# A change to a kernel

A Trainium2 kernel in raw Bass. Each change is traced through the code before it is run; then its result is given, and at the end why.

## The inputs

The reference program's inputs, by name, type and shape:

~~~text
x: float32 [12500, 16]
src: int32 [412500]
dst: int32 [412500]
edge_attr_8: float32 [412500, 8]
edge_weight: float32 [412500]
L0_gnn_W1: float32 [32, 16]
L0_gnn_b1: float32 [32]
L0_gnn_W2: float32 [16, 32]
L0_gnn_b2: float32 [16]
L1_gnn_node_enc_w0: float32 [16, 64]
L1_gnn_node_enc_b0: float32 [64]
L1_gnn_node_enc_w1: float32 [64, 64]
L1_gnn_node_enc_b1: float32 [64]
L1_gnn_node_enc_g: float32 [64]
L1_gnn_node_enc_beta: float32 [64]
L1_gnn_edge_enc_w0: float32 [8, 64]
L1_gnn_edge_enc_b0: float32 [64]
L1_gnn_edge_enc_w1: float32 [64, 64]
L1_gnn_edge_enc_b1: float32 [64]
L1_gnn_edge_enc_g: float32 [64]
L1_gnn_edge_enc_beta: float32 [64]
L1_gnn_edge_blk_w0: float32 [2, 192, 64]
L1_gnn_edge_blk_b0: float32 [2, 64]
L1_gnn_edge_blk_w1: float32 [2, 64, 64]
L1_gnn_edge_blk_b1: float32 [2, 64]
L1_gnn_edge_blk_g: float32 [2, 64]
L1_gnn_edge_blk_beta: float32 [2, 64]
L1_gnn_node_blk_w0: float32 [2, 128, 64]
L1_gnn_node_blk_b0: float32 [2, 64]
L1_gnn_node_blk_w1: float32 [2, 64, 64]
L1_gnn_node_blk_b1: float32 [2, 64]
L1_gnn_node_blk_g: float32 [2, 64]
L1_gnn_node_blk_beta: float32 [2, 64]
L1_gnn_dec_w0: float32 [64, 64]
L1_gnn_dec_b0: float32 [64]
L1_gnn_dec_w1: float32 [64, 16]
L1_gnn_dec_b1: float32 [16]
~~~

## The kernel

This version passes the check below. Parts that the changes do not touch are left out, as marked.

~~~python
import concourse.bass as bass
from concourse import mybir
from contextlib import ExitStack
F32, I32, BF16 = mybir.dt.float32, mybir.dt.int32, mybir.dt.bfloat16
ACT = mybir.ActivationFunctionType
ALU = mybir.AluOpType
AX = mybir.AxisListType
N = 12500
E = 412500
C = 98
NP = 128 * C
G = 8
NIT = 404
NT = NIT * G
NB = 26
NTL = NT - (NB - 1) * 128
EPS = 1e-5
# ... lines 18 to 26 left out
class Flow:
    def __init__(self, nc, kept):
        self.nc, self.kept = nc, kept
        self.q = {e: [] for e in ENGINES}
    def count(self, name, by):
        sem, n = self.kept[name] if name in self.kept else (self.kept["ctx"].enter_context(self.nc.semaphore(f"f_{name}")), 0)
        self.kept[name] = (sem, n + by)
        return self.kept[name]
    def op(self, e, fn, *toks):
        tok = self.count(e, 1)
        self.q[e].append((toks, fn, tok[0], 1))
        return tok
    def dma(self, e, name, fn, *toks):
        tok = self.count("d_" + name, 16)
        self.q[e].append((toks, fn, tok[0], 16))
        return tok
    def wait(self, e, *toks):
        self.q[e].append((toks, None, None, 0))
    def emit(self, e, eng):
        seen = {}
        for toks, fn, sem, inc in self.q[e]:
            for s, v in toks:
                if seen.get(s.name, 0) < v:
                    eng.wait_ge(s, v)
                    seen[s.name] = v
            if fn is not None:
                fn(eng).then_inc(sem, inc)
    def run(self, warm):
        def prog(e):
            def go(eng):
                if e == "scalar":
                    warm(eng)
                self.emit(e, eng)
            return go
        in_block(self.nc, {e: prog(e) for e in ENGINES if self.q[e]})
def bc(ap, shape):
    return ap.to_broadcast(shape)
def build(nc, a, out):
    ctx = ExitStack()
    with ctx:
        def sbuf(c, name, shape, dt=F32):
            return c.enter_context(nc.sbuf_tensor(name, shape, dt))
        def dram(name, shape, dt=F32):
            return nc.dram_tensor(name, shape, dt, kind="Internal").ap()
# ... lines 71 to 77 stand in the diff
        same_d = dram("same_d", (NT,))
        chain_d = dram("chain_d", (NT,))
        xs_d = dram("xs_d", (NP, 16))
        ys_d = dram("ys_d", (NP, 16))
# ... lines 82 to 86 left out
        ps = [ctx.enter_context(nc.psum_tensor(f"ps{i}", [128, 512], F32)) for i in range(6)]
        psw = ctx.enter_context(nc.psum_tensor("psw", [128, 1024], F32))
        ident = sbuf(ctx, "ident", [128, 128])
        iow = sbuf(ctx, "iow", [128, 128])
        iop = sbuf(ctx, "iop", [128, 1])
        ones = sbuf(ctx, "ones", [1, 128])
        wrm = sbuf(ctx, "wrm", [128, 2])
        dlT = sbuf(ctx, "dlT", [128, NT])
        gidx = sbuf(ctx, "gidx", [128, C], I32)
        lidx = sbuf(ctx, "lidx", [128, NB], I32)
# ... lines 97 to 99 left out
        cnt = sbuf(ctx, "cnt", [128, C])
        e_w1 = [sbuf(ctx, f"e_w1_{i}", [128, 128]) for i in range(3)]
        e_b1 = [sbuf(ctx, f"e_b1_{i}", [3, 512], BF16) for i in range(3)]
        ones3 = sbuf(ctx, "ones3", [3, 128], BF16)
        e_w0 = sbuf(ctx, "e_w0", [16, 128])
# ... lines 105 to 115 stand in the diff
        e_g = [sbuf(ctx, f"e_g{i}", [128, 64]) for i in range(3)]
        e_be = [sbuf(ctx, f"e_be{i}", [128, 64]) for i in range(3)]
        d_w0 = sbuf(ctx, "d_w0", [64, 64])
        d_w1 = sbuf(ctx, "d_w1", [64, 16])
        d_b1 = sbuf(ctx, "d_b1", [1, 16])
        g_w1 = sbuf(ctx, "g_w1", [16, 32])
        g_b1 = sbuf(ctx, "g_b1", [32, 1])
        g_w2 = sbuf(ctx, "g_w2", [32, 16])
        g_b2 = sbuf(ctx, "g_b2", [128, 16])
        def warm(eng):
            eng.activation(wrm[:, 1:2], wrm[:, 0:1], ACT.Silu)
        def newton(eng, y, v, t, m):
            eng.tensor_scalar(t.bitcast(I32), v.bitcast(I32), 1, None, ALU.arith_shift_right)
            eng.drain()
            eng.tensor_scalar(y.bitcast(I32), t.bitcast(I32), -1.0, MAGIC, ALU.mult, ALU.add)
            for _ in range(3):
                eng.drain()
                eng.tensor_tensor(t, y, y, ALU.mult)
                eng.drain()
                eng.scalar_tensor_tensor(out=m, in0=t, scalar=-0.5, in1=v, op0=ALU.mult, op1=ALU.mult)
                eng.drain()
                last = eng.scalar_tensor_tensor(out=y, in0=m, scalar=1.5, in1=y, op0=ALU.add, op1=ALU.mult)
            return last
        with ExitStack() as c:
            f = Flow(nc, kept)
            wsem = "w"
            def load(dst, src, *toks):
                return f.dma("sync", wsem, lambda eng: eng.dma_start(dst, src), *toks)
# ... lines 144 to 307 left out
            load(g_b2[:, :], a["L0_gnn_b2"].partition_broadcast(128))
            tw = load(xf[:, :, :], a["x"].rearrange("(p c) f -> p c f", p=128))
            def bdiag(dst, src, tok):
# ... lines 311 to 316 stand in the diff
                t = f.op("vector", lambda e, i=i: e.tensor_scalar(mm[i][:, :], mm[i][:, :], 1.0 / 64, None, ALU.mult), t)
                t2 = f.op("vector", lambda e, i=i: e.tensor_scalar(mb[i][:, :], mb[i][:, :], 1.0 / 64, None, ALU.mult), t2)
                if i < 3:
# ... lines 320 to 348 stand in the diff
                bdiag(zw[i], zt, t)
            f.wait("sync", kept["d_st"], kept["d_w"])
            f.run(lambda eng: None)
# ... lines 352 to 361 left out
        def done(eng, sem, j, off):
            v = j - (off - 1)
            if not isinstance(v, int) or v > 0:
                eng.wait_ge(sem, v)
# ... lines 366 to 371 left out
            eng.sem_inc(sem, 1)
        iow8 = bc(iow[:, :].rearrange("p (o e) -> p o e", o=1), [128, G, 128])
        def onehot(eng, P, j):
# ... lines 375 to 409 stand in the diff
        def edge_loop(tag, FG, table, seg_d, mlp=None, attr=False, expand=False, zsrc=(), zws=(), zout=None, ew2=None):
            L_GA = 2 if expand else 3
            FS = (64 if mlp else 0) + (FG if ew2 is not None else 0)
            FM = FS - FG if ew2 is not None else 64
            SP_ = 128 if FS == 80 else FS
            seg_rows = seg_d.rearrange("w t f -> w (t f)")
            with ExitStack() as c:
                def many(name, shape, dt=F32, n=2):
                    return [sbuf(c, f"{tag}_{name}{b}", shape, dt) for b in range(n)]
                def sem(name):
                    return c.enter_context(nc.semaphore(f"{tag}_{name}"))
# ... lines 421 to 425 left out
                R = many("R", [128, G, FS])
# ... lines 427 to 429 left out
                v_p, p_seg, a_seg = sem("vp"), sem("pseg"), sem("aseg")
# ... lines 431 to 437 left out
                if expand:
# ... lines 439 to 442 left out
                    a_pt, a_ab, p_b, v_add = sem("apt"), sem("aab"), sem("pb"), sem("vadd")
# ... lines 444 to 449 left out
                def sp(eng):
                    def step(j, i, b):
# ... lines 452 to 478 left out
                        if stage(j, L_ST):
# ... lines 480 to 482 left out
                            eng.dma_start(seg_rows[:, bass.ds((j - L_ST) * (G * FS), G * FS)], sg[k][:, :]).then_inc(s_so[k], 16)
# ... lines 484 to 540 left out
                def act(eng):
                    warm(eng)
                    def step(j, i, b):
# ... lines 544 to 553 left out
                        if stage(j, L_PT) and expand:
                            done(eng, a_ab, j, L_PT)
                            done(eng, p_b, j, L_PT + 2)
                            eng.activation(Pt[(b - L_PT) % 2][:, :], ab[:, :], ACT.Relu, bias=1.0, scale=-1.0).then_inc(a_pt, 1)
                        if stage(j, L_PRE) and mlp:
# ... lines 559 to 561 left out
                            if attr:
                                eng.activation(hT[k][:, :], ps[k][:, :], ACT.Silu, bias=e_b0[:, 0:1]).then_inc(a_h, 1)
                            else:
                                eng.activation(hT[k][:, :], ps[k][:, :], ACT.Silu).then_inc(a_h, 1)
                        if stage(j, L_SEG):
# ... lines 567 to 569 left out
                            eng.activation(sg[k][:, :].rearrange("p (t f) -> p t f", t=G),
                                           psw[:, 0:G * SP_].rearrange("p (t f) -> p t f", t=G)[:, :, 0:FS],
                                           ACT.Copy).then_inc(a_seg, 1)
                            if zout is not None:
                                done(eng, p_rt, j, L_SEG)
                                landed(eng, s_ro, 1, i, b, L_SEG + 2)
                                eng.activation(rT[k][:, :], ps[5][:, :], ACT.Copy).then_inc(a_rt, 1)
                    drive(eng, step, L_SEG)
                def pe(eng):
                    def step(j, i, b):
                        if stage(j, L_LN) and mlp:
# ... lines 581 to 586 left out
                            eng.matmul(ps[2 + k][:, :], ones3[:, :], mlp[1][:, :], start=False, stop=True,
                                       skip_group_check=True).then_inc(p_x, 1)
                        if stage(j, L_PRE) and mlp:
# ... lines 590 to 601 left out
                            last.then_inc(p_pre, 1)
                        if stage(j, L_SEG):
# ... lines 604 to 614 left out
                            last.then_inc(p_seg, 1)
                            if zout is not None:
                                done(eng, a_rt, j, L_SEG + 1)
                                for q in range(4):
# ... lines 619 to 621 left out
                                    else:
                                        for h in range(2):
                                            last = eng.matmul(ps[5][64 * h:64 * h + 64, 128 * q:128 * q + 128],
                                                              R[k][:, 2 * q + h, 0:64], ident[:, :], start=True, stop=True)
                                last.then_inc(p_rt, 1)
                        if stage(j, L_EXP) and expand:
# ... lines 628 to 631 left out
                            for s in range(G):
                                t = SLOT_TILE[s]
                                last = eng.matmul(pexp[k][:, 64 * s:64 * s + 64], Pt[k][:, 128 * t:128 * t + 128], Bw[k][:, t, :],
                                                  start=True, stop=True)
# ... lines 636 to 677 stand in the diff
        def b16(v):
            return bc(v[:, :].rearrange("p (c o) -> p c o", o=1), [128, C, 16])
        def norm16(f, x, t1, st, tok):
# ... lines 681 to 685 left out
            t = f.op("vector", lambda e: e.tensor_scalar(st[1][:, :], st[0][:, :], 1.0 / 16, EPS, ALU.mult, ALU.add), t)
            t = f.op("vector", lambda e: newton(e, st[2][:, :], st[1][:, :], st[0][:, :], st[3][:, :]), t)
# ... lines 688 to 717 stand in the diff
                t = f.op("vector", lambda e: e.tensor_tensor(dis[:, :], dis[:, :], y[:, :], ALU.mult), t, tp)
                t = f.op("vector", lambda e: e.tensor_tensor(xs[:, :, :], xf[:, :, :], b16(dis), ALU.mult), t)
                t = f.dma("sync", "o", lambda e: e.dma_start(xs_d.rearrange("(p c) f -> p (c f)", p=128), all16(xs)), t)
                f.wait("sync", t)
                f.run(warm)
# ... lines 723 to 729 stand in the diff
                tmp = sbuf(c, "c1t", [128, C, 64])
                f = Flow(nc, kept)
                gb = bc(e_g[0][:, :].rearrange("p (o f) -> p o f", o=1), [128, C, 64])
                bb = bc(e_be[0][:, :].rearrange("p (o f) -> p o f", o=1), [128, C, 64])
                cb = bc(cnt[:, :].rearrange("p (c o) -> p c o", o=1), [128, C, 64])
                t = f.op("vector", lambda e: e.tensor_tensor(tx[:, :, :], xf[:, :, :], b16(dis), ALU.mult))
# ... lines 736 to 768 stand in the diff
                b2 = bc(g_b2[:, :].rearrange("p (o f) -> p o f", o=1), [128, C, 16])
                t = f.op("vector", lambda e: e.tensor_tensor(agg[:, :, :], agg[:, :, :], ys[:, :, :], ALU.add))
                t = f.op("vector", lambda e: e.tensor_tensor(agg[:, :, :], agg[:, :, :], b16(dis), ALU.mult), t)
                t = f.op("vector", lambda e: e.tensor_tensor(agg[:, :, :], agg[:, :, :], b2, ALU.add), t)
# ... lines 773 to 859 stand in the diff
                    st = [sbuf(c, f"{tag}_st{i}", [128, C]) for i in range(4)]
                    t1 = sbuf(c, f"{tag}_t1", [128, C, 16])
# ... lines 862 to 865 left out
                    t = f.dma("sync", "out", lambda e: e.dma_start(
                        out[full * C:N, :].rearrange("(o c) f -> o (c f)", o=1),
# ... lines 868 to 894 stand in the diff
    from concourse import mybir as _mybir
    from concourse.bass_utils import run_bass_kernel_spmd as _run
# ... lines 897 to 903 left out
    src = padded(v.pop("src"), 0)
    dst = padded(v.pop("dst"), N)
    ew = slots(padded(v.pop("edge_weight"), 0))
    attr = padded(v.pop("edge_attr_8"), 0).reshape(NIT, 2, 4 * 128, 8).transpose(0, 1, 3, 2)
    arr = {}
# ... lines 909 to 911 left out
    base, last = dst[0::128], dst[127::128]
    arr["base_n"], arr["last_n"] = base, last
    arr["base_s"] = base.reshape(NIT, 2, 4).transpose(0, 2, 1).reshape(NT)
# ... lines 915 to 921 stand in the diff
    arr["w1t"], arr["w2t"] = v.pop("L0_gnn_W1").T, v.pop("L0_gnn_W2").T
    arr.update(v)
# ... lines 924 to 933 left out
~~~

## The check

Each version is built for the chip and then run in the instruction-level simulator with its race detector on. The run must end, and the outputs must be finite and agree with the reference within bounds. A version can fail by a data race, a semaphore race, a deadlock, NaN or inf, wrong values, a read of memory that it has not written, or a refusal by the build. The simulator fills memory that was never written with NaN and refuses most reads of bytes that still belong to an earlier tile. The race detector takes semaphore waits and drains, with what follows from them, as order. Queue order serves between TensorE's matmuls and transposes, except in the row-tile case below; on another engine it does not order a compute instruction's write after an earlier compute instruction's read, whatever the distance. It also counts as data races, when nothing orders them, two engines on one PSUM bank and 32-partition quadrant, reads included; two matmuls from different row tiles of one tiling mode into one bank and quadrant; and two Pool instructions in which different Q7 cores both read or both write the same 16 partitions, the cores being counted from each operand's start partition. A wait on an engine's compute instruction covers its earlier compute instructions. Most reads of SBUF or PSUM bytes last written under another tensor's name are refused, padding included.

## Change 1, to the kernel above

~~~diff
--- before.py
+++ after.py
@@ -71,7 +71,7 @@
         kept = {"ctx": ctx}
         dl_d = dram("dl_d", (NT * 128,), BF16)
         gi_d = dram("gi_d", (NP,), I32)
-        seg2_d = dram("seg2_d", (128, NT, 2))
+        seg4_d = dram("seg4_d", (128, NT, 4))
         seg80_d = dram("seg80_d", (128, NT, 80))
         seg16_d = dram("seg16_d", (128, NT, 16))
         seg64_d = dram("seg64_d", (128, NT, 64))
@@ -105,11 +105,11 @@
         e_b0 = sbuf(ctx, "e_b0", [128, 1])
         zw = [sbuf(ctx, f"zw{i}", [128, 128]) for i in range(3)]
         wab = [sbuf(ctx, f"wab{i}", [64, 128]) for i in range(2)]
-        bab = [sbuf(ctx, f"bab{i}", [1, 128]) for i in range(2)]
+        bab = [sbuf(ctx, f"bab{i}", [3, 512], BF16) for i in range(2)]
         n_w0 = sbuf(ctx, "n_w0", [16, 64])
         n_b0 = [sbuf(ctx, f"n_b0_{i}", [64, 1]) for i in range(4)]
         n_w1 = [sbuf(ctx, f"n_w1_{i}", [64, 64]) for i in range(3)]
-        n_b1 = [sbuf(ctx, f"n_b1_{i}", [1, 64]) for i in range(3)]
+        n_b1 = [sbuf(ctx, f"n_b1_{i}", [3, 256], BF16) for i in range(3)]
         nb_w0 = [sbuf(ctx, f"nb_w0_{i}", [128, 64]) for i in range(2)]
         n_g = [sbuf(ctx, f"n_g{i}", [128, 64]) for i in range(3)]
         n_be = [sbuf(ctx, f"n_be{i}", [128, 64]) for i in range(3)]
@@ -311,6 +311,18 @@
                 z = f.op("vector", lambda e: e.memset(dst[:, :], 0.0))
                 f.op("vector", lambda e: e.tensor_copy(dst[0:64, 0:64], src[0:64, :]), tok, z)
                 return f.op("vector", lambda e: e.tensor_copy(dst[64:128, 64:128], src[64:128, :]), tok, z)
+            def parts3(name, dst, rest, W, times, tok):
+                for k in range(3):
+                    part = sbuf(c, f"{name}_p{k}", [1, W * times], BF16)
+                    t = f.op("vector", lambda e, part=part, rest=rest: e.tensor_copy(
+                        part[:, :].rearrange("o (s f) -> o s f", s=times),
+                        bc(rest[:, :].rearrange("o (s f) -> o s f", s=1), [1, times, W])), tok)
+                    f.dma("sync", "st", lambda e, k=k, part=part: e.dma_start(dst[k:k + 1, :], part[:, :]), t)
+                    if k < 2:
+                        left = sbuf(c, f"{name}_r{k}", [1, W])
+                        tok = f.op("vector", lambda e, left=left, rest=rest, part=part: e.tensor_tensor(
+                            left[:, :], rest[:, :], part[:, 0:W], ALU.subtract), t)
+                        rest = left
             for i in range(6):
                 t = f.op("vector", lambda e, i=i: e.reduce_sum(mm[i][:, :], w1t[i][:, :], axis=AX.X), tw)
                 t2 = f.op("vector", lambda e, i=i: e.reduce_sum(mb[i][:, :], b1t[i][:, :], axis=AX.X), tw)
@@ -320,29 +332,21 @@
                     t = f.op("vector", lambda e, i=i: e.tensor_scalar(w1t[i][:, :], w1t[i][:, :], mm[i][:, 0:1], None, ALU.subtract), t)
                     t2 = f.op("vector", lambda e, i=i: e.tensor_scalar(b1t[i][:, :], b1t[i][:, :], mb[i][:, 0:1], None, ALU.subtract), t2)
                     bdiag(e_w1[i], w1t[i], t)
-                    rest = b1t[i]
-                    for k in range(3):
-                        part = sbuf(c, f"b1p{i}_{k}", [1, 512], BF16)
-                        t3 = f.op("vector", lambda e, part=part, rest=rest: e.tensor_copy(
-                            part[:, :].rearrange("o (s f) -> o s f", s=8),
-                            bc(rest[:, :].rearrange("o (s f) -> o s f", s=1), [1, 8, 64])), t2)
-                        f.dma("sync", "st", lambda e, i=i, k=k, part=part: e.dma_start(e_b1[i][k:k + 1, :], part[:, :]), t3)
-                        if k < 2:
-                            left = sbuf(c, f"b1r{i}_{k}", [1, 64])
-                            t2 = f.op("vector", lambda e, left=left, rest=rest, part=part: e.tensor_tensor(
-                                left[:, :], rest[:, :], part[:, 0:64], ALU.subtract), t3)
-                            rest = left
+                    parts3(f"e{i}", e_b1[i], b1t[i], 64, 8, t2)
                 else:
                     f.op("vector", lambda e, i=i: e.tensor_scalar(n_w1[i - 3][:, :], w1t[i][0:64, :], mm[i][0:64, 0:1], None, ALU.subtract), t)
-                    f.op("vector", lambda e, i=i: e.tensor_scalar(n_b1[i - 3][:, :], b1t[i][:, :], mb[i][:, 0:1], None, ALU.subtract), t2)
+                    t2 = f.op("vector", lambda e, i=i: e.tensor_scalar(b1t[i][:, :], b1t[i][:, :], mb[i][:, 0:1], None, ALU.subtract), t2)
+                    parts3(f"n{i}", n_b1[i - 3], b1t[i], 64, 4, t2)
             for s in range(2):
                 pb = ps[4 + s][0:1, 0:64]
                 p = f.op("tensor", lambda e, s=s, pb=pb: e.matmul(pb, bct[0][:, :], w0t[s][0:64, :], start=True, stop=False), tw)
                 if s:
                     p = f.op("tensor", lambda e, s=s, pb=pb: e.matmul(pb, bct[1][:, :], w0t[s][0:64, :], start=False, stop=False), tw)
                 p = f.op("tensor", lambda e, s=s, pb=pb: e.matmul(pb, ones[0:1, 0:1], b0t[s][:, :], start=False, stop=True), tw)
-                z = f.op("vector", lambda e, s=s: e.memset(bab[s][:, :], 0.0))
-                f.op("vector", lambda e, s=s, pb=pb: e.tensor_copy(bab[s][:, 64:128], pb), p, z)
+                both = sbuf(c, f"bab_f{s}", [1, 128])
+                z = f.op("vector", lambda e, both=both: e.memset(both[:, :], 0.0))
+                t = f.op("vector", lambda e, pb=pb, both=both: e.tensor_copy(both[:, 64:128], pb), p, z)
+                parts3(f"b{s}", bab[s], both, 128, 4, t)
             for i, (g, s) in enumerate([(0, 0), (0, 1), (1, 1)]):
                 zt = sbuf(c, f"zt{i}", [128, 64])
                 t = f.op("vector", lambda e, g=g, s=s, zt=zt: e.tensor_scalar(zt[:, :], w0t[s][:, :], gct[g][:, 0:1], None, ALU.mult), tw)
@@ -375,35 +379,37 @@
             return eng.tensor_tensor(P[:, :, :], iow8,
                                      bc(dlT[:, bass.ds(j * G, G)].rearrange("p (s o) -> p s o", o=1), [128, G, 128]),
                                      ALU.is_equal)
-        def degree_loop(ew2):
+        def degree_loop(ew4, segd, dlh, iowh):
+            iow8h = bc(iowh[:, :].rearrange("p (o e) -> p o e", o=1), [128, G, 128])
             with ExitStack() as c:
-                P = [sbuf(c, f"dP{b}", [128, G, 128]) for b in range(2)]
-                segd = sbuf(c, "segd", [128, NT, 2])
+                P = [sbuf(c, f"dP{b}", [128, G, 128], BF16) for b in range(4)]
                 v_p, p_s, a_e, d_s = [c.enter_context(nc.semaphore(f"dg_{n}")) for n in ("p", "s", "e", "d")]
                 def dve(eng):
                     def step(j, i, b):
-                        done(eng, p_s, j, 2)
-                        onehot(eng, P[b % 2], j).then_inc(v_p, 1)
+                        done(eng, p_s, j, 4)
+                        eng.tensor_tensor(P[b][:, :, :], iow8h,
+                                          bc(dlh[:, bass.ds(j * G, G)].rearrange("p (s o) -> p s o", o=1), [128, G, 128]),
+                                          ALU.is_equal).then_inc(v_p, 1)
                     drive(eng, step, 0)
                 def pe(eng):
                     def step(j, i, b):
                         done(eng, v_p, j, 0)
-                        done(eng, a_e, j, 2)
+                        done(eng, a_e, j, 4)
                         for s in range(G):
                             t = SLOT_TILE[s]
-                            last = eng.matmul(ps[b % 2][:, 2 * t:2 * t + 2], P[b % 2][:, s, :],
-                                              ew2[:, bass.ds(j * G + s, 1), :].rearrange("p o f -> p (o f)"), start=True, stop=True)
+                            last = eng.matmul(ps[b][:, 4 * t:4 * t + 4], P[b][:, s, :],
+                                              ew4[:, bass.ds(j * G + s, 1), :].rearrange("p o f -> p (o f)"), start=True, stop=True)
                         last.then_inc(p_s, 1)
                     drive(eng, step, 0)
                 def act(eng):
                     warm(eng)
                     def step(j, i, b):
                         done(eng, p_s, j, 0)
-                        eng.activation(segd[:, bass.ds(j * G, G), :].rearrange("p t f -> p (t f)"), ps[b % 2][:, 0:16],
+                        eng.activation(segd[:, bass.ds(j * G, G), :].rearrange("p t f -> p (t f)"), ps[b][:, 0:4 * G],
                                        ACT.Copy).then_inc(a_e, 1)
                     drive(eng, step, 0)
                     eng.wait_ge(a_e, NIT)
-                    eng.dma_start(seg2_d.rearrange("w t f -> w (t f)"), segd[:, :, :].rearrange("p t f -> p (t f)")).then_inc(d_s, 16)
+                    eng.dma_start(seg4_d.rearrange("w t f -> w (t f)"), segd[:, :, :].rearrange("p t f -> p (t f)")).then_inc(d_s, 16)
                     eng.wait_ge(d_s, 16)
                 in_block(nc, {"vector": dve, "tensor": pe, "scalar": act})
         L_IX, L_DL, L_BW, L_PT, L_EXP, L_ADD, L_Z, L_PRE, L_LN, L_SEG, L_ST = 0, 1, 2, 2, 3, 4, 4, 5, 6, 7, 8
@@ -636,42 +642,56 @@
                             last.then_inc(p_b, 1)
                     drive(eng, step, L_SEG)
                 in_block(nc, {"sync": sp, "gpsimd": pool, "vector": dve, "scalar": act, "tensor": pe})
-        def node_sums(tag, seg_d, FS, agg):
+        SUM_COLS = 20
+        def node_sums(f, c, tag, seg_d, FS, agg, meanwhile=None):
             rows = seg_d.rearrange("w t f -> (w t) f")
+            L = sbuf(c, f"{tag}_L", [128, NB, FS])
+            LT = sbuf(c, f"{tag}_LT", [FS, NB * 128])
+            BT = sbuf(c, f"{tag}_BT", [FS, NT])
+            K = sbuf(c, f"{tag}_K", [FS, NT])
+            tk = f.dma("sync", "k", lambda e: e.dma_start(K[:, :], same_d.partition_broadcast(FS)))
+            for q in range(NB):
+                t = f.dma("gpsimd", "l", lambda e, q=q: e.indirect_dma_start(
+                    out=L[:, q, :], out_offset=None, in_=rows, in_offset=bass.IndirectOffsetOnAxis(ap=lidx[:, q:q + 1], axis=0)))
+            before = some(meanwhile and meanwhile())
+            free = [None] * 6
+            for q in range(NB):
+                k = q % 6
+                p = f.op("tensor", lambda e, q=q, k=k: e.matmul(ps[k][0:FS, 0:128], L[:, q, :], ident[:, :], start=True, stop=True),
+                         t, *([free[k]] if free[k] else []))
+                free[k] = f.op("vector", lambda e, q=q, k=k: e.tensor_copy(LT[:, q * 128:q * 128 + 128], ps[k][0:FS, 0:128]), p)
+            z = f.op("vector", lambda e: e.memset(BT[:, 0:1], 0.0))
+            b = f.op("vector", lambda e: e.tensor_tensor(BT[:, 1:NT], LT[:, 0:NT - 1], K[:, 1:NT], ALU.mult), free[(NB - 1) % 6], tk)
+            tk = f.dma("sync", "k2", lambda e: e.dma_start(K[:, :], chain_d.partition_broadcast(FS)), b)
+            s = f.op("vector", lambda e: e.tensor_tensor_scan(LT[:, 0:NT], K[:, :], BT[:, :], 0.0, ALU.mult, ALU.add), b, z, tk)
+            for q in range(NB):
+                k, n = q % 6, (128 if q < NB - 1 else NTL)
+                p = f.op("tensor", lambda e, q=q, k=k, n=n: e.matmul(ps[k][0:n, 0:FS], LT[:, q * 128:q * 128 + n], ident[0:FS, 0:FS],
+                                                                    start=True, stop=True), s, free[k])
+                free[k] = f.op("vector", lambda e, q=q, k=k, n=n: e.tensor_copy(L[0:n, q, :], ps[k][0:n, 0:FS]), p)
+            end = free[(NB - 1) % 6]
+            t = f.dma("gpsimd", "a", lambda e: e.dma_start(
+                seg_d[0, 0:(NB - 1) * 128, :].rearrange("(q p) f -> p q f", p=128), L[:, 0:NB - 1, :], accum_op=ALU.add), end)
+            t = f.dma("gpsimd", "a", lambda e: e.dma_start(seg_d[0, (NB - 1) * 128:NT, :], L[0:NTL, NB - 1, :], accum_op=ALU.add), end)
+            toks = []
+            for lo in range(0, C, SUM_COLS):
+                for k in range(lo, min(C, lo + SUM_COLS)):
+                    t2 = f.dma("gpsimd", f"n{lo // SUM_COLS}", lambda e, k=k: e.indirect_dma_start(
+                        out=agg[:, k, :], out_offset=None, in_=rows, in_offset=bass.IndirectOffsetOnAxis(ap=gidx[:, k:k + 1], axis=0)), t, *before)
+                toks += [t2] * (min(C, lo + SUM_COLS) - lo)
+            return toks
+        def sums_of(tag, seg_d, FS, agg):
             with ExitStack() as c:
-                L = sbuf(c, f"{tag}_L", [128, NB, FS])
-                LT = sbuf(c, f"{tag}_LT", [FS, NB * 128])
-                BT = sbuf(c, f"{tag}_BT", [FS, NT])
-                K = sbuf(c, f"{tag}_K", [FS, NT])
                 f = Flow(nc, kept)
-                tk = f.dma("sync", "k", lambda e: e.dma_start(K[:, :], same_d.partition_broadcast(FS)))
-                for q in range(NB):
-                    t = f.dma("gpsimd", "l", lambda e, q=q: e.indirect_dma_start(
-                        out=L[:, q, :], out_offset=None, in_=rows, in_offset=bass.IndirectOffsetOnAxis(ap=lidx[:, q:q + 1], axis=0)))
-                free = [None] * 6
-                for q in range(NB):
-                    k = q % 6
-                    p = f.op("tensor", lambda e, q=q, k=k: e.matmul(ps[k][0:FS, 0:128], L[:, q, :], ident[:, :], start=True, stop=True),
-                             t, *([free[k]] if free[k] else []))
-                    free[k] = f.op("vector", lambda e, q=q, k=k: e.tensor_copy(LT[:, q * 128:q * 128 + 128], ps[k][0:FS, 0:128]), p)
-                z = f.op("vector", lambda e: e.memset(BT[:, 0:1], 0.0))
-                b = f.op("vector", lambda e: e.tensor_tensor(BT[:, 1:NT], LT[:, 0:NT - 1], K[:, 1:NT], ALU.mult), free[(NB - 1) % 6], tk)
-                tk = f.dma("sync", "k2", lambda e: e.dma_start(K[:, :], chain_d.partition_broadcast(FS)), b)
-                s = f.op("vector", lambda e: e.tensor_tensor_scan(LT[:, 0:NT], K[:, :], BT[:, :], 0.0, ALU.mult, ALU.add), b, z, tk)
-                for q in range(NB):
-                    k, n = q % 6, (128 if q < NB - 1 else NTL)
-                    p = f.op("tensor", lambda e, q=q, k=k, n=n: e.matmul(ps[k][0:n, 0:FS], LT[:, q * 128:q * 128 + n], ident[0:FS, 0:FS],
-                                                                        start=True, stop=True), s, free[k])
-                    free[k] = f.op("vector", lambda e, q=q, k=k, n=n: e.tensor_copy(L[0:n, q, :], ps[k][0:n, 0:FS]), p)
-                end = free[(NB - 1) % 6]
-                t = f.dma("gpsimd", "a", lambda e: e.dma_start(
-                    seg_d[0, 0:(NB - 1) * 128, :].rearrange("(q p) f -> p q f", p=128), L[:, 0:NB - 1, :], accum_op=ALU.add), end)
-                t = f.dma("gpsimd", "a", lambda e: e.dma_start(seg_d[0, (NB - 1) * 128:NT, :], L[0:NTL, NB - 1, :], accum_op=ALU.add), end)
-                for k in range(C):
-                    t2 = f.dma("gpsimd", "n", lambda e, k=k: e.indirect_dma_start(
-                        out=agg[:, k, :], out_offset=None, in_=rows, in_offset=bass.IndirectOffsetOnAxis(ap=gidx[:, k:k + 1], axis=0)), t)
-                f.wait("gpsimd", t2)
+                toks = node_sums(f, c, tag, seg_d, FS, agg)
+                f.wait("gpsimd", *toks[SUM_COLS - 1::SUM_COLS], toks[-1])
                 f.run(warm)
+        def skewed(groups):
+            groups, live, end = list(groups), [], object()
+            while groups or live:
+                live += groups[:1]
+                groups = groups[1:]
+                live = [g for g in live if next(g, end) is not end]
         GROUPS = [(g, min(4, C - g)) for g in range(0, C, 4)]
         def all16(ap):
             return ap[:, :, :].rearrange("p c f -> p (c f)")
@@ -688,30 +708,44 @@
             return f.op("vector", lambda e: e.tensor_tensor(x[:, :, :], x[:, :, :], b16(st[2]), ALU.mult), t)
         def some(*toks):
             return [t for t in toks if t is not None]
-        def transposed(f, src, g, m, K, bank, dst, src_tok, bank_free, dst_free):
+        def transposed(f, src, g, m, K, bank, dst, src_tok, bank_free, dst_free, by="scalar"):
             for i in range(m):
                 p = f.op("tensor", lambda e, i=i: e.matmul(bank[0:K, 128 * i:128 * i + 128], src(g + i), ident[:, :],
                                                            start=True, stop=True), *some(src_tok, bank_free))
-            return f.op("vector", lambda e: e.tensor_copy(dst[0:K, 0:128 * m], bank[0:K, 0:128 * m]), p, *some(dst_free)), p
+            if by == "scalar":
+                return f.op("scalar", lambda e: e.activation(dst[0:K, 0:128 * m], bank[0:K, 0:128 * m], ACT.Copy), p, *some(dst_free))
+            return f.op("vector", lambda e: e.tensor_copy(dst[0:K, 0:128 * m], bank[0:K, 0:128 * m]), p, *some(dst_free))
         NA = sbuf(ctx, "NA", [128, C, 128])
         with ExitStack() as cg:
             ew = sbuf(cg, "ew", [128, NT])
             ys = sbuf(cg, "ys", [128, C, 16])
             with ExitStack() as c:
-                ew2 = sbuf(c, "ew2", [128, NT, 2])
+                ew4 = NA[:, :, :].rearrange("p c f -> p (c f)")[:, 0:2 * NT].bitcast(BF16).rearrange("p (t f) -> p t f", f=4)
+                segd = sbuf(c, "segd", [128, NT, 4])
+                dlh, iowh = sbuf(c, "dlh", [128, NT], BF16), sbuf(c, "iowh", [128, 128], BF16)
                 f = Flow(nc, kept)
-                t = f.dma("sync", "ew", lambda e: e.dma_start(ew2[:, :, :].rearrange("p t f -> p (t f)"), a["ew_s"]))
-                t = f.op("vector", lambda e: e.tensor_copy(ew[:, :].rearrange("p (t o) -> p t o", o=1), ew2[:, :, 0:1]), t)
+                def part(k):
+                    return ew4[:, :, k:k + 1].rearrange("p t o -> p (t o)")
+                f.op("vector", lambda e: e.tensor_copy(dlh[:, :], dlT[:, :]))
+                f.op("vector", lambda e: e.tensor_copy(iowh[:, :], iow[:, :]))
+                left = segd[:, :, 0:1].rearrange("p t o -> p (t o)")
+                t = f.dma("sync", "ew", lambda e: e.dma_start(ew[:, :], a["ew_s"]))
+                f.op("gpsimd", lambda e: e.memset(part(3), 1.0))
+                t1 = f.op("vector", lambda e: e.tensor_copy(part(0), ew[:, :]), t)
+                t = f.op("vector", lambda e: e.tensor_tensor(left, ew[:, :], part(0), ALU.subtract), t1)
+                t1 = f.op("vector", lambda e: e.tensor_copy(part(1), left), t)
+                f.op("vector", lambda e: e.tensor_tensor(part(2), left, part(1), ALU.subtract), t1)
                 f.run(warm)
-                degree_loop(ew2)
+                degree_loop(ew4, segd, dlh, iowh)
             with ExitStack() as c:
-                agg = sbuf(c, "agg2", [128, C, 2])
-                node_sums("ns2", seg2_d, 2, agg)
+                agg = sbuf(c, "agg4", [128, C, 4])
+                sums_of("ns4", seg4_d, 4, agg)
                 dg, t1, t2, y = [sbuf(c, f"dg{i}", [128, C]) for i in range(4)]
                 xs = sbuf(c, "xs0", [128, C, 16])
                 f = Flow(nc, kept)
-                f.op("vector", lambda e: e.tensor_copy(cnt[:, :].rearrange("p (c o) -> p c o", o=1), agg[:, :, 1:2]))
-                t = f.op("vector", lambda e: e.tensor_scalar(dg[:, :].rearrange("p (c o) -> p c o", o=1), agg[:, :, 0:1], 1.0, None, ALU.add))
+                f.op("vector", lambda e: e.tensor_copy(cnt[:, :].rearrange("p (c o) -> p c o", o=1), agg[:, :, 3:4]))
+                t = f.op("vector", lambda e: e.reduce_sum(dg[:, :], agg[:, :, 0:3], axis=AX.X))
+                t = f.op("vector", lambda e: e.tensor_scalar(dg[:, :], dg[:, :], 1.0, None, ALU.add), t)
                 tp = f.op("vector", lambda e: e.tensor_scalar(dis[:, :], dg[:, :], 0.0, None, ALU.is_gt), t)
                 t = f.op("vector", lambda e: e.tensor_scalar(dg[:, :], dg[:, :], 1e-30, None, ALU.max), t, tp)
                 t = f.op("vector", lambda e: newton(e, y[:, :], dg[:, :], t1[:, :], t2[:, :]), t)
@@ -723,7 +757,7 @@
             edge_loop("g1", 16, xs_d, seg80_d, mlp=(e_w1[0], e_b1[0]), attr=True, zout=z_d, ew2=ew)
             with ExitStack() as c:
                 agg = sbuf(c, "agg80", [128, C, 80])
-                node_sums("ns80", seg80_d, 80, agg)
+                sums_of("ns80", seg80_d, 80, agg)
                 tx = sbuf(c, "tx", [128, C, 16])
                 xT = [sbuf(c, f"c1x{i}", [16, 512]) for i in range(2)]
                 hT = [sbuf(c, f"c1h{i}", [32, 512]) for i in range(2)]
@@ -736,33 +770,36 @@
                 t = f.op("vector", lambda e: e.tensor_tensor(tx[:, :, :], tx[:, :, :], agg[:, :, 64:80], ALU.add), t)
                 t = f.op("vector", lambda e: e.tensor_tensor(tx[:, :, :], tx[:, :, :], b16(dis), ALU.mult), t)
                 bf, xfree, hfree, hb, yb = [None] * 2, [None] * 2, [None] * 2, [None] * 2, [None] * 2
-                for n, (g, m) in enumerate(GROUPS):
+                def group(n, g, m):
                     k = n % 2
-                    ex, _ = transposed(f, lambda i: tx[:, i, :], g, m, 16, ps[k], xT[k], t, bf[k], xfree[k])
+                    ex = transposed(f, lambda i: tx[:, i, :], g, m, 16, ps[k], xT[k], t, bf[k], xfree[k], by="vector")
                     bf[k] = ex
-                    p = f.op("tensor", lambda e, k=k, m=m: e.matmul(ps[2 + k][0:32, 0:128 * m], g_w1[:, :], xT[k][:, 0:128 * m],
-                                                                   start=True, stop=True), ex, *some(hb[k]))
+                    yield
+                    p = f.op("tensor", lambda e: e.matmul(ps[2 + k][0:32, 0:128 * m], g_w1[:, :], xT[k][:, 0:128 * m],
+                                                          start=True, stop=True), ex, *some(hb[k]))
                     xfree[k] = p
-                    h = f.op("scalar", lambda e, k=k, m=m: e.activation(hT[k][:, 0:128 * m], ps[2 + k][0:32, 0:128 * m], ACT.Relu,
-                                                                       bias=g_b1[:, 0:1]), p, *some(hfree[k]))
+                    h = f.op("scalar", lambda e: e.activation(hT[k][:, 0:128 * m], ps[2 + k][0:32, 0:128 * m], ACT.Relu,
+                                                              bias=g_b1[:, 0:1]), p, *some(hfree[k]))
                     hb[k] = h
+                    yield
                     for i in range(m):
-                        p = f.op("tensor", lambda e, k=k, i=i: e.matmul(ps[4 + k][:, 16 * i:16 * i + 16], hT[k][:, 128 * i:128 * i + 128],
-                                                                       g_w2[:, :], start=True, stop=True), h, *some(yb[k]))
+                        p = f.op("tensor", lambda e, i=i: e.matmul(ps[4 + k][:, 16 * i:16 * i + 16], hT[k][:, 128 * i:128 * i + 128],
+                                                                   g_w2[:, :], start=True, stop=True), h, *some(yb[k]))
                     hfree[k] = p
-                    yb[k] = f.op("vector", lambda e, k=k, g=g, m=m: e.tensor_tensor(
+                    yb[k] = f.op("vector", lambda e: e.tensor_tensor(
                         ys[:, g:g + m, :], ps[4 + k][:, 0:16 * m].rearrange("p (c f) -> p c f", f=16),
                         bc(dis[:, g:g + m].rearrange("p (c o) -> p c o", o=1), [128, m, 16]), ALU.mult), p)
-                t = f.dma("sync", "o", lambda e: e.dma_start(ys_d.rearrange("(p c) f -> p (c f)", p=128), all16(ys)), yb[k], yb[1 - k])
+                skewed(group(n, g, m) for n, (g, m) in enumerate(GROUPS))
+                t = f.dma("sync", "o", lambda e: e.dma_start(ys_d.rearrange("(p c) f -> p (c f)", p=128), all16(ys)), yb[0], yb[1])
                 f.wait("sync", t)
-                t1 = f.op("vector", lambda e: e.tensor_tensor(NA[:, :, 64:128], agg[:, :, 0:64], gb, ALU.mult))
-                t2 = f.op("vector", lambda e: e.tensor_tensor(tmp[:, :, :], cb, bb, ALU.mult))
-                f.op("vector", lambda e: e.tensor_tensor(NA[:, :, 64:128], NA[:, :, 64:128], tmp[:, :, :], ALU.add), t1, t2)
+                t1 = f.op("gpsimd", lambda e: e.tensor_tensor(NA[:, :, 64:128], agg[:, :, 0:64], gb, ALU.mult))
+                t2 = f.op("gpsimd", lambda e: e.tensor_tensor(tmp[:, :, :], cb, bb, ALU.mult))
+                f.op("gpsimd", lambda e: e.tensor_tensor(NA[:, :, 64:128], NA[:, :, 64:128], tmp[:, :, :], ALU.add), t1, t2)
                 f.run(warm)
             edge_loop("g2", 16, ys_d, seg16_d, ew2=ew)
             with ExitStack() as c:
                 agg = sbuf(c, "agg16", [128, C, 16])
-                node_sums("ns16", seg16_d, 16, agg)
+                sums_of("ns16", seg16_d, 16, agg)
                 f = Flow(nc, kept)
                 st = [sbuf(c, f"c2s{i}", [128, C]) for i in range(4)]
                 t1 = sbuf(c, "c2t", [128, C, 16])
@@ -773,87 +810,113 @@
                 t = f.op("vector", lambda e: e.tensor_tensor(xf[:, :, :], xf[:, :, :], agg[:, :, :], ALU.add), t)
                 norm16(f, xf, t1, st, t)
                 f.run(warm)
-        def node_phase(tag, K, src, w0, b0, stage_i, add, nxt=None, dec=False):
+        def node_phase(tag, K, src, w0, b0, stage_i, add, nxt=None, dec=False, edges=None):
             with ExitStack() as c:
                 f = Flow(nc, kept)
                 def two(name, shape):
                     return [sbuf(c, f"{tag}_{name}{b}", shape) for b in range(2)]
                 xT, hT, sq, rr = two("xT", [K, 512]), two("hT", [64, 512]), two("sq", [128, 4, 64]), two("rr", [128, 4, 64])
                 nT, AB = two("nT", [64, 512]), two("AB", [128, 4, 128])
-                d2 = two("d2", [64, 512])
+                d2 = two("d2", [64, 512]) if dec else None
                 sc = [two(n, [128, 4]) for n in ("ss", "vv", "yy", "tt", "mm")]
                 fin = sbuf(c, f"{tag}_fin", [128, C, 16]) if dec else None
                 w1, b1 = n_w1[stage_i], n_b1[stage_i]
                 F_ = {}
+                if edges is not None:
+                    agg = sbuf(c, f"{tag}_agg", [128, C, 64])
+                    def offsets():
+                        t = f.op("gpsimd", lambda e: e.tensor_tensor(
+                            agg[:, :, :], bc(cnt[:, :].rearrange("p (c o) -> p c o", o=1), [128, C, 64]),
+                            bc(e_be[edges][:, :].rearrange("p (o f) -> p o f", o=1), [128, C, 64]), ALU.mult))
+                        return f.op("gpsimd", lambda e: e.tensor_tensor(NA[:, :, 64:128], NA[:, :, 64:128], agg[:, :, :], ALU.add), t)
+                    ready = node_sums(f, c, f"{tag}_ns", seg64_d, 64, agg, offsets)
                 def g_(name, k):
                     return some(F_.get((name, k)))
-                for n, (g, m) in enumerate(GROUPS):
+                def group(n, g, m):
                     k = n % 2
                     W = 128 * m
-                    ex, _ = transposed(f, src, g, m, K, ps[0], xT[k], None, F_.get("b0"), F_.get(("xT", k)))
+                    t = None
+                    if edges is not None:
+                        av, sv = agg[:, g:g + m, :], NA[:, g:g + m, 64:128]
+                        t = f.op("vector", lambda e: e.tensor_tensor(
+                            av, av, bc(e_g[edges][:, :].rearrange("p (o f) -> p o f", o=1), [128, m, 64]), ALU.mult),
+                            ready[g], ready[g + m - 1])
+                        t = f.op("vector", lambda e: e.tensor_tensor(sv, sv, av, ALU.add), t)
+                        yield
+                    ex = transposed(f, src, g, m, K, ps[0], xT[k], t, F_.get("b0"), F_.get(("xT", k)))
                     F_["b0"] = ex
-                    p = f.op("tensor", lambda e, k=k, W=W: e.matmul(ps[1][0:64, 0:W], w0[:, :], xT[k][:, 0:W], start=True, stop=True),
+                    yield
+                    p = f.op("tensor", lambda e: e.matmul(ps[1][0:64, 0:W], w0[:, :], xT[k][:, 0:W], start=True, stop=True),
                              ex, *some(F_.get("b1")))
                     F_[("xT", k)] = p
-                    h = f.op("scalar", lambda e, k=k, W=W: e.activation(hT[k][:, 0:W], ps[1][0:64, 0:W], ACT.Silu, bias=b0[:, 0:1]),
+                    h = f.op("scalar", lambda e: e.activation(hT[k][:, 0:W], ps[1][0:64, 0:W], ACT.Silu, bias=b0[:, 0:1]),
                              p, *g_("hT", k))
                     F_["b1"] = h
+                    yield
                     for i in range(m):
                         o = ps[2 + k][:, 64 * i:64 * i + 64]
-                        f.op("tensor", lambda e, o=o: e.matmul(o, ones[0:1, :], b1[0:1, :], start=True, stop=False), h, *g_("b2", k))
-                        p = f.op("tensor", lambda e, o=o, k=k, i=i: e.matmul(o, hT[k][:, 128 * i:128 * i + 128], w1[:, :],
-                                                                             start=False, stop=True), h)
+                        f.op("tensor", lambda e, i=i, o=o: e.matmul(o, hT[k][:, 128 * i:128 * i + 128], w1[:, :],
+                                                                    start=i == 0, stop=False, skip_group_check=True), h, *g_("b2", k))
+                    p = f.op("tensor", lambda e: e.matmul(ps[2 + k][:, 0:64 * m], ones3[:, :], b1[:, 0:64 * m],
+                                                          start=False, stop=True, skip_group_check=True))
                     F_[("hT", k)] = p
                     x4 = ps[2 + k][:, 0:64 * m].rearrange("p (c f) -> p c f", f=64)
-                    s = f.op("scalar", lambda e, k=k, m=m, x4=x4: e.activation(sq[k][:, 0:m, :], x4, ACT.Square), p, *g_("sq", k))
+                    s = f.op("scalar", lambda e: e.activation(sq[k][:, 0:m, :], x4, ACT.Square), p, *g_("sq", k))
+                    yield
                     ss, vv, yy, tt, mq = [z[k][:, 0:m] for z in sc]
-                    t = f.op("vector", lambda e, k=k, m=m, ss=ss: e.reduce_sum(ss, sq[k][:, 0:m, :], axis=AX.X), s)
+                    t = f.op("vector", lambda e: e.reduce_sum(ss, sq[k][:, 0:m, :], axis=AX.X), s)
                     F_[("sq", k)] = t
-                    t = f.op("vector", lambda e, ss=ss, vv=vv: e.tensor_scalar(vv, ss, 1.0 / 64, EPS, ALU.mult, ALU.add), t)
-                    t = f.op("vector", lambda e, yy=yy, vv=vv, tt=tt, mq=mq: newton(e, yy, vv, tt, mq), t)
-                    t = f.op("vector", lambda e, k=k, m=m, x4=x4, yy=yy: e.tensor_tensor(
+                    t = f.op("vector", lambda e: e.tensor_scalar(vv, ss, 1.0 / 64, EPS, ALU.mult, ALU.add), t)
+                    t = f.op("vector", lambda e: newton(e, yy, vv, tt, mq), t)
+                    t = f.op("vector", lambda e: e.tensor_tensor(
                         rr[k][:, 0:m, :], x4, bc(yy.rearrange("p (c o) -> p c o", o=1), [128, m, 64]), ALU.mult), t)
                     F_[("b2", k)] = t
                     gb = bc(n_g[stage_i][:, :].rearrange("p (o f) -> p o f", o=1), [128, m, 64])
                     bb = bc(n_be[stage_i][:, :].rearrange("p (o f) -> p o f", o=1), [128, m, 64])
-                    t = f.op("vector", lambda e, k=k, m=m, gb=gb: e.tensor_tensor(rr[k][:, 0:m, :], rr[k][:, 0:m, :], gb, ALU.mult), t)
+                    t = f.op("vector", lambda e: e.tensor_tensor(rr[k][:, 0:m, :], rr[k][:, 0:m, :], gb, ALU.mult), t)
                     nv = NA[:, g:g + m, 0:64]
                     if add:
-                        t = f.op("vector", lambda e, k=k, m=m, bb=bb: e.tensor_tensor(rr[k][:, 0:m, :], rr[k][:, 0:m, :], bb, ALU.add), t)
-                        t = f.op("vector", lambda e, k=k, m=m, nv=nv: e.tensor_tensor(nv, nv, rr[k][:, 0:m, :], ALU.add), t)
+                        t = f.op("vector", lambda e: e.tensor_tensor(rr[k][:, 0:m, :], rr[k][:, 0:m, :], bb, ALU.add), t)
+                        t = f.op("vector", lambda e: e.tensor_tensor(nv, nv, rr[k][:, 0:m, :], ALU.add), t)
                     else:
-                        t = f.op("vector", lambda e, k=k, m=m, bb=bb, nv=nv: e.tensor_tensor(nv, rr[k][:, 0:m, :], bb, ALU.add), t)
-                    ex, _ = transposed(f, lambda i: NA[:, i, 0:64], g, m, 64, ps[4], nT[k], t, F_.get("b4"), F_.get(("nT", k)))
+                        t = f.op("vector", lambda e: e.tensor_tensor(nv, rr[k][:, 0:m, :], bb, ALU.add), t)
+                    yield
+                    ex = transposed(f, lambda i: NA[:, i, 0:64], g, m, 64, ps[4], nT[k], t, F_.get("b4"), F_.get(("nT", k)))
                     F_["b4"] = ex
+                    yield
                     if nxt is not None:
                         for i in range(m):
                             o = ps[5][:, 128 * i:128 * i + 128]
-                            f.op("tensor", lambda e, o=o: e.matmul(o, ones[0:1, :], bab[nxt][0:1, :], start=True, stop=False), *some(F_.get("b5")))
-                            p = f.op("tensor", lambda e, o=o, k=k, i=i: e.matmul(o, nT[k][:, 128 * i:128 * i + 128], wab[nxt][:, :],
-                                                                                 start=False, stop=True), ex)
+                            f.op("tensor", lambda e, o=o, i=i: e.matmul(o, nT[k][:, 128 * i:128 * i + 128], wab[nxt][:, :],
+                                                                        start=i == 0, stop=False, skip_group_check=True),
+                                 ex, *some(F_.get("b5")))
+                        p = f.op("tensor", lambda e: e.matmul(ps[5][:, 0:W], ones3[:, :], bab[nxt][:, 0:W],
+                                                              start=False, stop=True, skip_group_check=True))
                         F_[("nT", k)] = p
-                        t = f.op("scalar", lambda e, k=k, W=W, m=m: e.activation(
+                        t = f.op("scalar", lambda e: e.activation(
                             AB[k][:, 0:m, :].rearrange("p c f -> p (c f)"), ps[5][:, 0:W], ACT.Copy), p, *g_("AB", k))
                         F_["b5"] = t
-                        f.dma("sync", f"ab{k}", lambda e, k=k, g=g, m=m: e.dma_start(
+                        f.dma("sync", f"ab{k}", lambda e: e.dma_start(
                             ta_d.rearrange("(p c) f -> p c f", p=128)[:, g:g + m, :], AB[k][:, 0:m, 0:64]), t)
-                        F_[("AB", k)] = f.dma("sync", f"ab{k}", lambda e, k=k, g=g, m=m: e.dma_start(
+                        F_[("AB", k)] = f.dma("sync", f"ab{k}", lambda e: e.dma_start(
                             tb_d[0:NP, :].rearrange("(p c) f -> p c f", p=128)[:, g:g + m, :], AB[k][:, 0:m, 64:128]), t)
                     if dec:
-                        p = f.op("tensor", lambda e, k=k, W=W: e.matmul(ps[5][0:64, 0:W], d_w0[:, :], nT[k][:, 0:W], start=True, stop=True),
+                        p = f.op("tensor", lambda e: e.matmul(ps[5][0:64, 0:W], d_w0[:, :], nT[k][:, 0:W], start=True, stop=True),
                                  ex, *some(F_.get("b5")))
                         F_[("nT", k)] = p
-                        h = f.op("scalar", lambda e, k=k, W=W: e.activation(d2[k][:, 0:W], ps[5][0:64, 0:W], ACT.Silu, bias=n_b0[3][:, 0:1]),
+                        h = f.op("scalar", lambda e: e.activation(d2[k][:, 0:W], ps[5][0:64, 0:W], ACT.Silu, bias=n_b0[3][:, 0:1]),
                                  p, *g_("d2", k))
                         F_["b5"] = h
+                        yield
                         for i in range(m):
                             o = psw[:, 16 * i:16 * i + 16]
                             f.op("tensor", lambda e, o=o: e.matmul(o, ones[0:1, :], d_b1[0:1, :], start=True, stop=False), *some(F_.get("b6")))
-                            p = f.op("tensor", lambda e, o=o, k=k, i=i: e.matmul(o, d2[k][:, 128 * i:128 * i + 128], d_w1[:, :],
-                                                                                 start=False, stop=True), h)
+                            p = f.op("tensor", lambda e, o=o, i=i: e.matmul(o, d2[k][:, 128 * i:128 * i + 128], d_w1[:, :],
+                                                                            start=False, stop=True), h)
                         F_[("d2", k)] = p
-                        F_["b6"] = f.op("vector", lambda e, g=g, m=m: e.tensor_tensor(
+                        F_["b6"] = f.op("vector", lambda e: e.tensor_tensor(
                             fin[:, g:g + m, :], psw[:, 0:16 * m].rearrange("p (c f) -> p c f", f=16), xf[:, g:g + m, :], ALU.add), p)
+                skewed(group(n, g, m) for n, (g, m) in enumerate(GROUPS))
                 if nxt is not None:
                     f.wait("sync", F_[("AB", 0)], F_[("AB", 1)])
                 if dec:
@@ -868,27 +931,11 @@
                         fin[full:full + 1, 0:N - full * C, :].rearrange("p c f -> p (c f)")), t)
                     f.wait("sync", t)
                 f.run(warm)
-        def add_edges(tag, i):
-            with ExitStack() as c:
-                agg = sbuf(c, f"{tag}_agg", [128, C, 64])
-                tmp = sbuf(c, f"{tag}_tmp", [128, C, 64])
-                node_sums(f"{tag}_ns", seg64_d, 64, agg)
-                f = Flow(nc, kept)
-                gb = bc(e_g[i][:, :].rearrange("p (o f) -> p o f", o=1), [128, C, 64])
-                bb = bc(e_be[i][:, :].rearrange("p (o f) -> p o f", o=1), [128, C, 64])
-                cb = bc(cnt[:, :].rearrange("p (c o) -> p c o", o=1), [128, C, 64])
-                t = f.op("vector", lambda e: e.tensor_tensor(tmp[:, :, :], cb, bb, ALU.mult))
-                t2 = f.op("vector", lambda e: e.tensor_tensor(agg[:, :, :], agg[:, :, :], gb, ALU.mult))
-                t = f.op("vector", lambda e: e.tensor_tensor(tmp[:, :, :], tmp[:, :, :], agg[:, :, :], ALU.add), t, t2)
-                f.op("vector", lambda e: e.tensor_tensor(NA[:, :, 64:128], NA[:, :, 64:128], tmp[:, :, :], ALU.add), t)
-                f.run(warm)
         node_phase("ne", 16, lambda i: xf[:, i, :], n_w0, n_b0[0], 0, False, nxt=0)
         edge_loop("s0", 64, ta_d, seg64_d, mlp=(e_w1[1], e_b1[1]), expand=True, zsrc=(z_d,), zws=(zw[0],), zout=r_d)
-        add_edges("ae0", 1)
-        node_phase("n0", 128, lambda i: NA[:, i, :], nb_w0[0], n_b0[1], 1, True, nxt=1)
+        node_phase("n0", 128, lambda i: NA[:, i, :], nb_w0[0], n_b0[1], 1, True, nxt=1, edges=1)
         edge_loop("s1", 64, ta_d, seg64_d, mlp=(e_w1[2], e_b1[2]), expand=True, zsrc=(z_d, r_d), zws=(zw[1], zw[2]))
-        add_edges("ae1", 2)
-        node_phase("n1", 128, lambda i: NA[:, i, :], nb_w0[1], n_b0[2], 2, True, dec=True)
+        node_phase("n1", 128, lambda i: NA[:, i, :], nb_w0[1], n_b0[2], 2, True, dec=True, edges=2)
 def kernel(**inputs):
     import numpy as _np
     import concourse.bacc as _bacc
@@ -915,7 +962,7 @@
     for n, x in (("base_pq", base), ("last_pq", last)):
         x = _np.concatenate([x, _np.full(NB * 128 - NT, 16000, x.dtype)])
         arr[n] = x.reshape(NB, 128).T
-    arr["ew_s"] = _np.stack([ew, _np.ones_like(ew)], axis=2).reshape(128, NT * 2)
+    arr["ew_s"] = ew
     arr["attr_t"] = attr.reshape(NIT, 16, 512)
     x = v.pop("x")
     arr["x"] = _np.concatenate([x, _np.zeros((NP - N, 16), x.dtype)])
~~~

### Trace

1. Hunks in order.
 - `seg2_d` becomes `seg4_d` (128, NT, 4).
 - `bab` becomes [3,512] bf16 and `n_b1` becomes [3,256] bf16.
 - `parts3` splits a row into three bf16 parts and now serves `e_b1`, `n_b1` and `bab`.
 - `degree_loop` uses four bf16 `P` buffers, banks `ps[b]`, and takes `ew4`, `segd`, `dlh`, `iowh`.
 - `node_sums` now runs inside a caller's Flow and returns one token per column, with semaphores n0 to n4. `sums_of` and `skewed` are new, and `transposed` gains `by`.
 - The weights are split into `ew4`, a bf16 view of `NA`. The degree is a sum of three columns.
 - The c1 loop is skewed, and three ops move to gpsimd.
 - `node_phase` is skewed, its `n_b1` and `bab` biases come last over the bank, and it merges the edge sums. `add_edges` is removed.
 - On the host, `ew_s` is plain `ew`.

2. `parts3`. Part k is a copy of `rest` broadcast `times` over. For `bab` W=128, times=4 gives 512; for `n_b1` 64*4=256; for `e_b1` 64*8=512. Each matches its destination row. The DMA waits for `t`; `left` waits for `t`; the next copy waits for `left`. `dst`, `name` and `W` are parameters, and the loop names are bound as defaults. For `both`, the copy waits `p, z`, so all 128 columns exist. The closing `f.wait("sync", kept["d_st"], ...)` takes the final count, which covers every row DMA.

3. Split of the weights. `ew4` takes `2 * NT` = 6464 fp32 columns of 98*128 = 12544, which is 12928 bf16 = NT*4. Part 0 waits for the load; `left` waits for part 0; part 1 waits for `left`; part 2 waits for part 1. Part 3 comes from Pool at other bytes (offset 6 of each 8). Could `left` inside `segd` leave unwritten bytes to be read? Only column 0 is read there, and every `segd` column is later written by ACT before the DMA. Three bf16 parts hold 24 bits, so the sum keeps fp32 accuracy.

4. Degree loop. Does `P[b]` rotate over four? `drive` is left out, so the range of `b` cannot be read; NIT=404=4*101 fits four. `done(eng, p_s, j, 4)` waits for j-3: at j=4 it is 1, so trip 0 of PE is finished; at j=403 it is 400, covering trip 399. `done(eng, a_e, j, 4)` gives the same for `ps[b]`. ACT waits for j+1. Matmul columns 4t..4t+3, t up to 7, fill 0..31, and ACT reads `0:4 * G` = 32. ACT and PE are then on different banks. Local indices that must match `iow` are at most 127, exact in bf16; the ones column counts as before. Both matmul operands are bf16 with fp32 output.

5. `node_sums` tokens. lo = 0, 20, 40, 60, 80; counts 20,20,20,20,18. Each batch has its own semaphore, and its token is the batch's last. Could a group straddle batches? Groups of four start at multiples of four and 20 is a multiple of four; the last is (96, 2) in batch 4. Indices 19, 39, 59, 79 and the last in `sums_of` name all five. The gathers wait for `t`, the count after both accumulating DMAs.

6. `offsets`. The Pool product writes `agg`, the Pool add waits for its token, and the first gather into `agg` waits for `*before`. That closes both the WAW and the WAR. The Vector add into `NA[..., 64:128]` waits for `ready[g]`, whose gather was issued after that token. With `meanwhile` None, `some(None)` is empty.

7. PSUM hand-over inside one Flow. The sums use ps[0..5], evacuated by Vector. Group 0's first transpose has no `b0` token. It does wait for `t` of the Vector add on `sv`, a later Vector op, and a wait on an engine covers its earlier ones. Banks 1 to 5 are written later by PE in queue order after that wait. ACT's first read of ps[0] follows PE.

8. Skew. `live` runs oldest first, so group n's stage s falls in round n+s. A parity buffer written in stage a and freed in stage b is safe if b <= a+2. With edges: xT 1 then 2, hT 2 then 3, sq and ps[2+k] 3 then 4, nT 5 then 6, d2 6 then 7. Banks 0, 1, 4, 5 and `psw` are freed in the stage that fills them (`b0`, `b1`, `b4`, `b5`, `b6`). In c1, hT is filled in stage 1 and freed in stage 2. Every token is recorded before it is looked up.

9. Late binding. Lambdas now read `k`, `m`, `W`, `x4`, `yy`, `nv` from the generator's frame; each is constant per group, and `i`, `o` are still bound. In c1, `t` is never assigned in `group`, so it is the `tx` token.

10. Same-engine hazards on Vector. rr[k] of group n+2 is overwritten after the wait for its own newton token, which is later than group n's last read of rr. `ss` is overwritten after Vector has waited on newton's predecessor in group n. `av` and `sv` are separate columns per group. The `nv` write follows the PE transpose through ACT's Square.

11. Bias last. `start=i == 0` clears the bank's bits once; for i=1..3 `start=False` finds clear bits and overwrites; then `ones3` x `b1[:, 0:64 * m]` adds on set bits, as the Trainium skill's PSUM page describes for groups in one bank. For m=2 the widths are 128 and 256. Bank 5 takes W=512 at most, one bank. All operands start at partition 0, so the row tile stays 0. ps[2+k] is read by ACT, then by Vector after ACT's token.

12. Deadlock? Pool: gathers L, offsets, wait `end`, accumulate, wait, gather. Vector reaches `end` before any `ready` wait. PE and Vector need only earlier work, and sync's `k2` precedes the `ab` DMAs. No cycle.

13. Space for n1, per partition: NA 50176, agg 25088, L/LT/BT/K 45824, work buffers with fin, st and t1 about 38.8 KB, persistent tensors about 39 KB with one hidden line uncertain. About 199 KB without that hidden line, against about 212,800 bytes. Elsewhere persistent growth is 1792 bytes; the edge loops' total cannot be formed.

14. c1's Pool ops: t1 reads agg columns 0:64 while Vector only reads agg; the final add waits t1 and t2. Nobody else touches `NA` or `tmp` there. Block ends rely on `in_block`, left out.

15. Weighing. No fault follows from the printed lines. The riskiest new access is PE's reuse of the sum banks in the merged Flow, closed by the `ready[g]`-to-`sv` Vector token. The remainder is the hidden `drive` range and edge-loop space. The forecast is a pass.

Verdict before the run: it passes the check (chance of passing: 83 in 100).

### Result

The version passed the check.

## Why change 1 passed

A near version failed with a data race:

~~~text
RaceCondition: Single-core race (core 0)
WRITE(n0_agg) without proper synchronization with prior op READ(n0_agg) which is Pool instruction #10093, but this WRITE is only synchronized with Pool instructions through #10092. The current op is SDMA packets on SWDGE queue 0 (qPoolDynamic) engines 0,1,2,3,4,5,6,7,8,9,10,11,12,13,14,15 (#10102 on engine 0).
Prior Instruction I-13605 :  PL TensorTensor wait:S[f_gpsimd]>=13 out=[dt.float32@NA_set+64:[[12544, 128], [128, 98], [1, 64]]] in=[dt.float32@NA_set+64:[[12544, 128], [128, 98], [1, 64]], dt.float32@n0_agg_set:[[6272, 128], [1, 6272]]] op=AluOpType.add  update:S[f_gpsimd]++1
[cut]
~~~

From that version to this one:

~~~diff
--- before.py
+++ after.py
@@ -644,5 +644,5 @@
                 in_block(nc, {"sync": sp, "gpsimd": pool, "vector": dve, "scalar": act, "tensor": pe})
         SUM_COLS = 20
-        def node_sums(f, c, tag, seg_d, FS, agg):
+        def node_sums(f, c, tag, seg_d, FS, agg, meanwhile=None):
             rows = seg_d.rearrange("w t f -> (w t) f")
             L = sbuf(c, f"{tag}_L", [128, NB, FS])
@@ -654,4 +654,5 @@
                 t = f.dma("gpsimd", "l", lambda e, q=q: e.indirect_dma_start(
                     out=L[:, q, :], out_offset=None, in_=rows, in_offset=bass.IndirectOffsetOnAxis(ap=lidx[:, q:q + 1], axis=0)))
+            before = some(meanwhile and meanwhile())
             free = [None] * 6
             for q in range(NB):
@@ -677,5 +678,5 @@
                 for k in range(lo, min(C, lo + SUM_COLS)):
                     t2 = f.dma("gpsimd", f"n{lo // SUM_COLS}", lambda e, k=k: e.indirect_dma_start(
-                        out=agg[:, k, :], out_offset=None, in_=rows, in_offset=bass.IndirectOffsetOnAxis(ap=gidx[:, k:k + 1], axis=0)), t)
+                        out=agg[:, k, :], out_offset=None, in_=rows, in_offset=bass.IndirectOffsetOnAxis(ap=gidx[:, k:k + 1], axis=0)), t, *before)
                 toks += [t2] * (min(C, lo + SUM_COLS) - lo)
             return toks
@@ -822,12 +823,12 @@
                 w1, b1 = n_w1[stage_i], n_b1[stage_i]
                 F_ = {}
-                ready = {}
                 if edges is not None:
                     agg = sbuf(c, f"{tag}_agg", [128, C, 64])
-                    t = f.op("gpsimd", lambda e: e.tensor_tensor(
-                        agg[:, :, :], bc(cnt[:, :].rearrange("p (c o) -> p c o", o=1), [128, C, 64]),
-                        bc(e_be[edges][:, :].rearrange("p (o f) -> p o f", o=1), [128, C, 64]), ALU.mult))
-                    t = f.op("gpsimd", lambda e: e.tensor_tensor(NA[:, :, 64:128], NA[:, :, 64:128], agg[:, :, :], ALU.add), t)
-                    ready = dict(enumerate((s, t) for s in node_sums(f, c, f"{tag}_ns", seg64_d, 64, agg)))
+                    def offsets():
+                        t = f.op("gpsimd", lambda e: e.tensor_tensor(
+                            agg[:, :, :], bc(cnt[:, :].rearrange("p (c o) -> p c o", o=1), [128, C, 64]),
+                            bc(e_be[edges][:, :].rearrange("p (o f) -> p o f", o=1), [128, C, 64]), ALU.mult))
+                        return f.op("gpsimd", lambda e: e.tensor_tensor(NA[:, :, 64:128], NA[:, :, 64:128], agg[:, :, :], ALU.add), t)
+                    ready = node_sums(f, c, f"{tag}_ns", seg64_d, 64, agg, offsets)
                 def g_(name, k):
                     return some(F_.get((name, k)))
@@ -840,5 +841,5 @@
                         t = f.op("vector", lambda e: e.tensor_tensor(
                             av, av, bc(e_g[edges][:, :].rearrange("p (o f) -> p o f", o=1), [128, m, 64]), ALU.mult),
-                            *ready[g], *ready[g + m - 1])
+                            ready[g], ready[g + m - 1])
                         t = f.op("vector", lambda e: e.tensor_tensor(sv, sv, av, ALU.add), t)
                         yield
~~~

The easiest place to break was `agg` in `node_phase` with `edges` set. Pool first uses it as scratch: `offsets` writes `cnt` times `e_be` into it, and a second `tensor_tensor` reads it while adding into `NA[:, :, 64:128]`. The final indirect gathers then overwrite the same bytes.

In the near version those gathers waited only for `t`, the accumulating DMAs. That chain runs back through `end` on Vector and never waits for the Pool add. The add's token was paired into `ready`, so only Vector's later multiply waited for it.

The message names exactly this pair: the SDMA write of `n0_agg` against the `op=AluOpType.add` that reads `n0_agg_set`, Pool #10093, with synchronization only through #10092. The add's own wait, `S[f_gpsimd]>=13`, covers the multiply in front of it.

Here `offsets` returns the add's token, `before` holds it, and each gather carries `t, *before`. Vector's `ready[g]` wait then implies the add as well.

The deciding rule is the check's: on Pool, queue order does not order a DMA's write after an earlier compute instruction's read. The Trainium skill's GPSIMD page agrees that completion gates only what waits on the instruction's semaphore, and does not hold back the next Pool instruction.

On a chip. No chip run of this version is shown, and a pass in the simulator leaves that open.

The trace in hindsight. The forecast was right. Step 6 decided it: "the first gather into `agg` waits for `*before`", which is the missing edge in the near version. Step 15 ranked the reuse of the sum banks as riskier; step 7 closes that with the Vector token. Steps 4, 13, 14 and 15 rested partly on left-out lines: the range of `b` in `drive`, one hidden persistent allocation, `in_block`, and edge-loop space. The pass settles, for this build and simulator run, that the space fits and that the rotation over four buffers is ordered.

To carry over. When a buffer serves as Pool scratch before DMAs issued from Pool refill it, check that Pool has waited for the scratch's last reader, or has made an explicit drain, before it issues those DMAs; a wait placed only on the later consumer does not protect the overwrite.
